# A change to a kernel

A Trainium2 kernel in raw Bass. Each change is traced through the code before it is run; then its result is given, and at the end why.

## The inputs

From the reference program:

~~~python
kernel_name = 'mk_conv_seq_d2_conv_nchw512_3c52a3'
~~~

The reference program's inputs, by name, type and shape:

~~~text
x: float32 [8, 512, 32, 32]
L0_conv_gn_scale: float32 [512]
L0_conv_gn_bias: float32 [512]
L0_conv_qkv_w: float32 [1536, 512]
L0_conv_qkv_b: float32 [1536]
L0_conv_proj_w: float32 [512, 512]
L0_conv_proj_b: float32 [512]
L1_conv_Wq: float32 [64, 512]
L1_conv_bq: float32 [64]
L1_conv_Wk: float32 [64, 512]
L1_conv_bk: float32 [64]
L1_conv_Wv: float32 [512, 512]
L1_conv_bv: float32 [512]
L1_conv_gamma: float32 [1]
~~~

## The kernel

This version passes the check below. Parts that the changes do not touch are left out, as marked.

~~~python
from contextlib import ExitStack
import concourse.bass as bass
from concourse import mybir
F32 = mybir.dt.float32
F32R = mybir.dt.float32r
I32 = mybir.dt.int32
ALU = mybir.AluOpType
ACT = mybir.ActivationFunctionType
AX_X = mybir.AxisListType.X
P = 128
B, C, N = 8, 512, 1024
KC = C // P
BANK = 512
HALVES = N // BANK
HEADS, HD = 8, 64
PAIRS = HEADS // 2
QT = N // P
KT = N // P
UNIT = 4
UQ = UNIT * P // 2
GROUP = 16
DQK = 64
EPS = 1e-5
S_BANK, T_BANK, O_BANK = 0, 4, 6
QK_ITEMS = 2 * PAIRS * HALVES
V_ITEMS = N // P
PJ_ITEMS = KC * HALVES
STEPS = HEADS * QT
UNITS = STEPS // UNIT
def layer0(nc, x, w_qkv, w_proj, gn_scale, gn_bias, b_qk, b_v, b_proj, eye, x1_dram):
    q_dram = [nc.dram_tensor(f"q_{p}_scratch", (C, N), F32, kind="Internal").ap() for p in ("hi", "lo")]
    k_dram = [nc.dram_tensor(f"k_{p}_scratch", (C, N), F32, kind="Internal").ap() for p in ("hi", "lo")]
    v_dram = nc.dram_tensor("v_scratch", (HEADS, N, HD), F32, kind="Internal").ap()
    with ExitStack() as ctx:
        def sb(name, shape, dt=F32):
            return ctx.enter_context(nc.sbuf_tensor(name, shape, dt))
        def sem(name):
            return ctx.enter_context(nc.semaphore(name))
        ps = ctx.enter_context(nc.psum_tensor("ps0", [P, 8, BANK], F32))
        wq = [sb(f"wqkv_{p}", [P, KC, 3 * C], F32R) for p in ("hi", "lo")]
        wp = [sb(f"wproj_{p}", [P, KC, C], F32R) for p in ("hi", "lo")]
        ho = [sb(f"ho_{p}", [P, KC, N], F32R) for p in ("hi", "lo")]
        q_st = sb("q_st", [P, 2, N], F32R)
        k_hh = sb("k_hh", [P, 2, N], F32R)
        k_ll = sb("k_ll", [P, 2, N], F32R)
# ... lines 46 to 48 left out
        qk_stage = [sb(f"qk_stage_{p}", [P, 2, BANK], F32R) for p in ("hi", "lo")]
        v_stage = sb("v_stage", [P, 2, BANK])
        xb = sb("xb", [P, KC, N])
# ... lines 52 to 55 left out
        bv_row = sb("bv_row", [P, C])
# ... lines 57 to 65 left out
        gn = sb("gn", [P, 64])
        bqk_sb, scale_sb, bias_sb, bproj_sb = par[:, 0:8], par[:, 8:12], par[:, 12:16], par[:, 16:20]
        consts_in = sem("consts_in")
        w_in = [sem(f"w_in_{i}") for i in range(4)]
        x_in = sem("x_in")
        w_hi_done = sem("w_hi_done")
        w_lo_done = sem("w_lo_done")
        setup_done = sem("setup_done")
        gn_chain = sem("gn_chain")
        gn_done = sem("gn_done")
        h_hi_done = sem("h_hi_done")
        h_lo_done = sem("h_lo_done")
        qkv_ready = sem("qkv_ready")
        qk_hi_done = sem("qk_hi_done")
        qk_lo_done = sem("qk_lo_done")
        v_done = sem("v_done")
        qk_stored = [sem(f"qk_stored_{i}") for i in range(2)]
        v_stored = [sem(f"v_stored_{i}") for i in range(2)]
        qk_loaded = [sem(f"qk_loaded_{i}") for i in range(2)]
# ... lines 85 to 96 left out
        o_done = sem("o_done")
        o_moved = [sem(f"o_moved_{i}") for i in range(2)]
        xr_in = sem("xr_in")
        pj_most = sem("pj_most")
        pj_ready = sem("pj_ready")
        pj_done = sem("pj_done")
        x1_stored = sem("x1_stored")
# ... lines 104 to 106 left out
        res = pt[:, 0, :, :].rearrange("p k n -> p (k n)").rearrange("p (j n) -> p j n", n=BANK)
        def x_tiles(b):
            return x[b].rearrange("(k p) n -> p k n", p=P)
        def starts(b, pair):
            return b * STEPS + pair * 2 * QT, b * UNITS + pair * 4
        def over_pairs(eng, b, body):
            body(*starts(b, 0), None, 0, True, False)
            with eng.Fori(0, PAIRS - 2) as middle:
                body(*starts(b, middle + 1), b * UNITS + middle * 4 + 2, middle + 1, False, False)
            body(*starts(b, PAIRS - 1), b * UNITS + (PAIRS - 2) * 4 + 2, PAIRS - 1, False, True)
        with nc.Block() as block:
            @block.sync
            def _(sp):
                sp.dma_start(xb[:], x_tiles(0)).then_inc(x_in, 16)
                sp.dma_start(ident[:], eye).then_inc(consts_in, 16)
                sp.dma_start(bqk_sb, b_qk).then_inc(consts_in, 16)
                sp.dma_start(scale_sb, gn_scale).then_inc(consts_in, 16)
                sp.dma_start(bias_sb, gn_bias).then_inc(consts_in, 16)
                sp.dma_start(bproj_sb, b_proj).then_inc(consts_in, 16)
                sp.dma_start(bv_row[:], b_v.broadcast_to([P, C])).then_inc(consts_in, 16)
                for block_of in range(4):
                    src = w_proj if block_of == 3 else w_qkv[:, block_of * C:(block_of + 1) * C]
                    sp.dma_start(w_raw[block_of], src.rearrange("(k p) o -> p k o", p=P)).then_inc(w_in[block_of], 16)
                def load_stacks(rows, e):
                    lo, hi = slice(0, HD), slice(HD, P)
                    for dst, src in ((q_st[lo, e, :], q_dram[0]), (q_st[hi, e, :], q_dram[1]),
                                     (k_hh[lo, e, :], k_dram[0]), (k_hh[hi, e, :], k_dram[0]),
                                     (k_ll[lo, e, :], k_dram[1]), (k_ll[hi, e, :], k_dram[1])):
                        sp.dma_start(dst.bitcast(F32), src[rows, :]).then_inc(qk_loaded[e], 16)
                def load_v(head, e):
                    sp.dma_start(v_sb[:, e, :, :], v_dram[head].rearrange("(t p) d -> p t d", p=P)).then_inc(v_loaded[e], 16)
                with sp.Fori(0, B) as b:
                    for i in range(QK_ITEMS):
                        tile, half = i // 2, i % 2
                        pair, dst = tile // 2, (q_dram, k_dram)[tile % 2]
                        sp.wait_ge(qk_lo_done, b * QK_ITEMS + i + 1)
                        for part in range(2):
                            sp.dma_start(dst[part][pair * P:(pair + 1) * P, half * BANK:(half + 1) * BANK],
                                         qk_stage[part][:, i % 2, :].bitcast(F32)).then_inc(qk_stored[i % 2], 16)
                        if i == 5:
                            for slot in range(2):
                                sp.wait_ge(qk_stored[slot], b * 16 * QK_ITEMS + 64)
                            for e in range(2):
                                load_stacks(slice(e * HD, (e + 1) * HD), e)
                    sp.wait_ge(h_lo_done, b * KC + KC)
                    sp.dma_start(xb[:], x_tiles((b + 1) % B)).then_inc(x_in, 16)
                    for i in range(V_ITEMS):
                        sp.wait_ge(v_done, b * V_ITEMS + i + 1)
                        sp.dma_start(v_dram[:, i * P:(i + 1) * P, :].rearrange("h p d -> p h d"),
                                     v_stage[:, i % 2, :].rearrange("p (h d) -> p h d", h=HEADS)).then_inc(v_stored[i % 2], 16)
                    v_count = sp.to_reg(b * 8 * V_ITEMS + 8 * V_ITEMS)
                    qk_count = sp.to_reg(b * 16 * QK_ITEMS + 16 * QK_ITEMS)
                    for slot in range(2):
                        sp.wait_ge(v_stored[slot], v_count)
                        sp.wait_ge(qk_stored[slot], qk_count)
                    for e in range(2):
                        load_v(e, e)
                    with sp.Fori(0, PAIRS - 1) as pair:
                        for e in range(2):
                            head = pair * 2 + 2 + e
                            rows = bass.ds(head * HD, HD)
                            scores_of = sp.to_reg(b * STEPS + pair * 2 * QT + (e + 1) * QT)
                            values_of = sp.to_reg(b * UNITS + pair * 4 + (e + 1) * 2)
                            sp.wait_ge(s_ready, scores_of)
                            load_stacks(rows, e)
                            sp.wait_ge(pv_ready, values_of)
                            load_v(head, e)
                    tiles = x_tiles(b)
                    sp.wait_ge(pv_ready, b * UNITS + UNITS - 1)
                    sp.dma_start(res.rearrange("p j n -> p (j n)").rearrange("p (k n) -> p k n", k=KC), tiles).then_inc(xr_in, 16)
            @block.gpsimd
            def _(pool):
                def move_unit(u, slot, head_pair, e, half):
                    if slot is not None:
                        pool.wait_ge(o_done, u + 1)
                    for part in range(2):
                        for c in range(2):
                            dst = ho[part][e * HD:(e + 1) * HD, bass.ds(head_pair, 1),
                                           half * BANK + c * UQ:half * BANK + (c + 1) * UQ]
                            src = o_stage[c * HD:(c + 1) * HD, slot, part:part + 1, :]
                            pool.dma_start(dst.bitcast(F32), src.bitcast(F32)).then_inc(o_moved[slot], 16)
                with pool.Fori(0, B) as b:
                    with pool.Fori(0, PAIRS) as pair:
                        for k in range(4):
                            move_unit(b * UNITS + pair * 4 + k, k % 2, pair, k // 2, k % 2)
                    for j in range(PJ_ITEMS):
                        o, half = j // 2, j % 2
                        pool.wait_ge(pj_done, b * PJ_ITEMS + j + 1)
                        pool.dma_start(x1_dram[b, o * P:(o + 1) * P, half * BANK:(half + 1) * BANK],
                                       res[:, j, :]).then_inc(x1_stored, 16)
                pool.wait_ge(x1_stored, B * PJ_ITEMS * 16)
            @block.scalar
            def _(act):
                def weights_hi(i):
                    act.wait_ge(w_in[i], 16)
                    nc.scalar.activation(w_parts[0][i], w_raw[i], ACT.Copy, scale=HD ** -0.5 if i == 0 else 1.0
                                         ).then_inc(w_hi_done, 1)
                def exp(s, t, u_par):
                    act.wait_ge(max_done, s + 1)
                    nc.scalar.activation(pr[:, t % 2, :],
                                         ps[:, S_BANK + 2 * (t % 2):S_BANK + 2 * (t % 2) + 2, :].rearrange("p a n -> p (a n)"),
                                         ACT.Exp, bias=neg_max[:, t % 4:t % 4 + 1], scale=1.0,
                                         accum_out=row_sum[:, u_par, t % UNIT:t % UNIT + 1]).then_inc(exp_done, 1)
                def bc_copy(u, par):
                    act.wait_ge(pv_ready, u + 1)
                    nc.scalar.activation(r_bc[:, par, :], ps[:, O_BANK + par, UQ:2 * UQ], ACT.Copy).then_inc(bc_done, 1)
                def pair_steps(s0, u0, back, pair, first, last):
                    for i in range(2 * QT):
                        act.wait_ge(t_ready, 2 * s0 + 2 * i + 1)
                        nc.scalar.activation(pt[:, (i // UNIT) % 2, 0:4, (i % UNIT) * P:(i % UNIT + 1) * P],
                                             ps[:, T_BANK, :].rearrange("p (k q) -> p k q", k=4), ACT.Copy).then_inc(t_act, 1)
                        if i % UNIT == UNIT - 1 and not (first and i < UNIT):
                            bc_copy(u0 + i // UNIT - 1, (i // UNIT - 1) % 2)
                        if not (last and i == 2 * QT - 1):
                            exp(s0 + i + 1, (i + 1) % QT, ((i + 1) // UNIT) % 2)
                def split_hi(b, k):
                    act.wait_ge(gn_done, b * KC + k + 1)
                    nc.scalar.activation(ho[0][:, k, :], xb[:, k, :], ACT.Identity, bias=bias_sb[:, k:k + 1],
                                         scale=1.0).then_inc(h_hi_done, 1)
                weights_hi(0)
                weights_hi(1)
                for k in range(KC):
                    split_hi(0, k)
                weights_hi(2)
                weights_hi(3)
                with act.Fori(0, B) as b:
                    for i in range(QK_ITEMS):
                        tile = i // 2
                        col = (tile % 2) * 4 + tile // 2
                        act.wait_ge(qkv_ready, b * (QK_ITEMS + V_ITEMS) + i + 1)
                        if i >= 2:
                            act.wait_ge(qk_stored[i % 2], b * 16 * QK_ITEMS + (i // 2) * 32)
                        nc.scalar.activation(qk_stage[0][:, i % 2, :], ps[:, S_BANK + i % 4, :], ACT.Identity,
                                             bias=bqk_sb[:, col:col + 1], scale=1.0).then_inc(qk_hi_done, 1)
                    exp(b * STEPS, 0, 0)
                    over_pairs(act, b, pair_steps)
                    bc_copy(b * UNITS + UNITS - 1, 1)
                    act.wait_ge(pj_most, b + 1)
                    for k in range(KC - 1):
                        split_hi(b + 1, k)
                    act.wait_ge(pj_ready, b * PJ_ITEMS + PJ_ITEMS)
                    split_hi(b + 1, KC - 1)
            @block.vector
            def _(dve):
                def weights_lo(i):
                    dve.wait_ge(w_hi_done, i + 1)
                    if i == 0:
                        last = nc.vector.scalar_tensor_tensor(w_parts[1][i], w_raw[i], HD ** -0.5, w_parts[0][i].bitcast(F32),
                                                              ALU.mult, ALU.subtract)
                    else:
                        last = nc.vector.tensor_tensor(w_parts[1][i], w_raw[i], w_parts[0][i].bitcast(F32), ALU.subtract)
                    last.then_inc(w_lo_done, 1)
                NEWTON = 4
                GN_LINKS = 16 + 3 * NEWTON
                sv = st[:].rearrange("p (s c) -> p s c", s=2)
                means = stt[:, 0:32].rearrange("p (g c) -> p g c", c=GROUP)
                sq3 = sq[:].rearrange("p (g c) -> p g c", c=GROUP)
                group_mean = gs[:, 2:4].unsqueeze(2).broadcast_to([P, 2, GROUP])
                var, root, tmp = gs[:, 4:6], gs[:, 6:8], gs[:, 8:10]
                def norm_stats(b, k, half):
                    if k == 0 and half == 0:
                        dve.wait_ge(x_in, b * 16 + 16)
                    last = nc.vector.bn_stats(bn6[:, k, half, :], xb[:, k, half * BANK:(half + 1) * BANK])
                    if k == KC - 1 and half == 1:
                        last.then_inc(gn_chain, 1)
                def norm_chain(b, part):
                    done = [(0, 6, 10, 12 + 3 * (NEWTON - 2), 12 + 3 * NEWTON)[part]]
                    def wait():
                        done[0] += 1
                        dve.wait_ge(gn_chain, b * GN_LINKS + done[0])
# ... lines 277 to 302 left out
                    if part in (2, 3):
# ... lines 304 to 309 left out
                        for _ in range(2 if part == 3 else NEWTON - 2):
                            wait()
                            nc.vector.tensor_tensor(tmp, root, root, ALU.mult).then_inc(gn_chain, 1)
                            wait()
                            nc.vector.tensor_tensor(tmp, tmp, var, ALU.mult).then_inc(gn_chain, 1)
                            wait()
                            nc.vector.scalar_tensor_tensor(root, tmp, 1.5, root, ALU.add, ALU.mult).then_inc(gn_chain, 1)
                    if part == 4:
                        wait()
                        nc.vector.tensor_copy(means, group_mean)
                        nc.vector.tensor_copy(stt[:, 32:64].rearrange("p (g c) -> p g c", c=GROUP),
                                              root.unsqueeze(2).broadcast_to([P, 2, GROUP])).then_inc(gn_chain, 1)
                        wait()
                        nc.vector.transpose(gn[:], stt[:]).then_inc(gn_chain, 1)
                        wait()
                        nc.vector.tensor_tensor(gn[:, 32:32 + KC], gn[:, 32:32 + KC], scale_sb, ALU.mult).then_inc(gn_chain, 1)
                        wait()
                def norm_apply(k):
                    nc.vector.tensor_scalar(xb[:, k, :], xb[:, k, :], gn[:, k:k + 1], gn[:, 32 + k:33 + k],
                                            ALU.subtract, ALU.mult).then_inc(gn_done, 1)
                def row_max(s, t):
                    dve.wait_ge(s_ready, s + 1)
                    nc.vector.tensor_reduce(neg_max[:, t % 4:t % 4 + 1],
                                            ps[:, S_BANK + 2 * (t % 2):S_BANK + 2 * (t % 2) + 2, :].rearrange("p a n -> p (a n)"),
                                            AX_X, ALU.max, negate=True).then_inc(max_done, 1)
                def inverse_sums(s, u, par):
# ... lines 336 to 339 left out
                    nc.vector.tensor_copy(r_rep[:].rearrange("p j (c d) -> p j c d", c=2),
                                          rv.unsqueeze(3).broadcast_to([P, 2, 2, HD])).then_inc(rep_done, 1)
                def unit_out(u, par, wait_stage, k_stage):
                    dve.wait_ge(bc_done, u + 1)
# ... lines 344 to 351 left out
                def pair_steps(s0, u0, back, pair, first, last):
                    for i in range(2 * QT):
# ... lines 354 to 363 left out
                                unit_out(u0 + k - 1, (k - 1) % 2, not (first and k <= 2),
                                         (u0 + former if first else back + 2 + former) * 32)
                        if last:
                            if i < 2 * KC:
                                norm_stats(b_next, i // 2, i % 2)
                            elif i < 2 * KC + 5:
                                norm_chain(b_next, i - 2 * KC)
                            elif i < 2 * QT - 1:
                                norm_apply(i - 2 * KC - 5)
                            else:
                                norm_apply(2)
                                norm_apply(3)
                def split_lo(b, k):
                    dve.wait_ge(h_hi_done, b * KC + k + 1)
                    nc.vector.scalar_tensor_tensor(ho[1][:, k, :], xb[:, k, :], bias_sb[:, k:k + 1], ho[0][:, k, :].bitcast(F32),
                                                   ALU.add, ALU.subtract).then_inc(h_lo_done, 1)
                def project_out(b, j):
                    dve.wait_ge(pj_ready, b * PJ_ITEMS + j + 1)
                    nc.vector.scalar_tensor_tensor(res[:, j, :], ps[:, j, :], bproj_sb[:, j // 2:j // 2 + 1], res[:, j, :],
                                                   ALU.add, ALU.add).then_inc(pj_done, 1)
                dve.wait_ge(consts_in, 96)
                nc.vector.tensor_scalar(par[:, 0:4], par[:, 0:4], HD ** -0.5, None, ALU.mult).then_inc(setup_done, 1)
                for k in range(KC):
                    for half in range(HALVES):
                        norm_stats(0, k, half)
                for part in range(5):
                    norm_chain(0, part)
                for k in range(KC):
                    norm_apply(k)
                dve.wait_ge(setup_done, 1)
                weights_lo(0)
                weights_lo(1)
                for k in range(KC):
                    split_lo(0, k)
                weights_lo(2)
                weights_lo(3)
                with dve.Fori(0, B) as b:
                    b_next = b + 1
                    for i in range(QK_ITEMS):
                        tile = i // 2
                        col = (tile % 2) * 4 + tile // 2
                        dve.wait_ge(qk_hi_done, b * QK_ITEMS + i + 1)
                        nc.vector.scalar_tensor_tensor(qk_stage[1][:, i % 2, :], ps[:, S_BANK + i % 4, :], bqk_sb[:, col:col + 1],
                                                       qk_stage[0][:, i % 2, :].bitcast(F32), ALU.add, ALU.subtract
                                                       ).then_inc(qk_lo_done, 1)
                    row_max(b * STEPS, 0)
                    for i in range(V_ITEMS):
                        dve.wait_ge(qkv_ready, b * (QK_ITEMS + V_ITEMS) + QK_ITEMS + i + 1)
                        if i >= 2:
                            dve.wait_ge(v_stored[i % 2], b * V_ITEMS * 8 + (i // 2) * 16)
                        nc.vector.tensor_tensor(v_stage[:, i % 2, :], ps[:, O_BANK + i % 2, :], bv_row[:], ALU.add).then_inc(v_done, 1)
                    for slot in range(2):
                        dve.wait_ge(v_stored[slot], b * V_ITEMS * 8 + V_ITEMS * 8)
                    over_pairs(dve, b, pair_steps)
                    unit_out(b * UNITS + UNITS - 1, 1, True, (b * UNITS + UNITS - 2) * 32)
# ... lines 419 to 424 left out
                    for j in range(4, PJ_ITEMS):
                        project_out(b, j)
                    dve.wait_ge(x1_stored, b * PJ_ITEMS * 16 + PJ_ITEMS * 16)
            @block.tensor
            def _(pe):
                THREE = ((0, 0), (0, 1), (1, 0))
                def scores(s, e, t):
                    for half in range(HALVES):
                        for n, k_parts in enumerate((k_hh, k_ll)):
                            last = nc.tensor.matmul(ps[:, S_BANK + 2 * (t % 2) + half, :], q_st[:, e, t * P:(t + 1) * P],
                                                    k_parts[:, e, half * BANK:(half + 1) * BANK], start=(n == 0), stop=(n == 1))
                    last.then_inc(s_ready, 1)
                def transposes(t):
                    for j in range(2):
                        for k in range(4):
                            last = nc.tensor.transpose(ps[:, T_BANK + j, k * P:(k + 1) * P],
                                                       pr[:, t % 2, (4 * j + k) * P:(4 * j + k + 1) * P], ident[:])
                        last.then_inc(t_ready, 1)
                def sums_across(par):
                    for j in range(2):
                        last = nc.tensor.transpose(ps[:, O_BANK + par, UQ + j * P:UQ + (j + 1) * P], r_rep[:, j, :], ident[:])
                    last.then_inc(pv_ready, 1)
                def values(par, e, k_tiles):
                    for k in k_tiles:
                        for c in range(2):
                            nc.tensor.matmul(ps[c * HD:(c + 1) * HD, O_BANK + par, 0:UQ], v_sb[:, e, k, :],
                                                    pt[:, par, k, c * UQ:(c + 1) * UQ], start=(k == 0), stop=(k == KT - 1))
                def pair_steps(s0, u0, back, pair, first, last):
                    for i in range(2 * QT):
# ... lines 454 to 462 left out
                        if not (first and i < UNIT):
                            k = i // UNIT - 1
                            if i % UNIT == 0:
# ... lines 466 to 468 left out
                                if not (first and k < 2):
                                    pe.wait_ge(o_done, u0 + k - 1 if first else back + k + 1)
                            values(k % 2, (k // 2) % 2, range(2 * (i % UNIT), 2 * (i % UNIT) + 2))
                            if i % UNIT == UNIT - 1:
# ... lines 473 to 475 left out
                        if not (first and i == 0):
                            pe.wait_ge(t_act, s0 + i)
                            pe.wait_ge(t_dve, s0 + i)
                        transposes(i % QT)
                def head_loads(s0, d):
                    return (s0 + 2 * QT * (d // 2)) // (2 * QT) + 1
                pe.wait_ge(w_lo_done, 2)
                with pe.Fori(0, B) as b:
                    for i in range(QK_ITEMS):
                        tile, half = i // 2, i % 2
                        col = ((tile % 2) * 4 + tile // 2) * P
                        if i >= 4:
                            pe.wait_ge(qk_lo_done, b * QK_ITEMS + i - 3)
                        for k in range(KC):
                            if i == 0:
                                pe.wait_ge(h_lo_done, b * KC + k + 1)
                            for n, (w, h) in enumerate(THREE):
                                last = nc.tensor.matmul(ps[:, S_BANK + i % 4, :], wq[w][:, k, col:col + P],
                                                        ho[h][:, k, half * BANK:(half + 1) * BANK],
                                                        start=(k == 0 and n == 0), stop=(k == KC - 1 and n == 2))
                        last.then_inc(qkv_ready, 1)
                    pe.wait_ge(qk_loaded[0], (b * PAIRS + 1) * 96)
                    pe.wait_ge(qk_lo_done, b * QK_ITEMS + QK_ITEMS)
                    scores(b * STEPS, 0, 0)
                    pe.wait_ge(w_lo_done, 4)
                    for i in range(V_ITEMS):
                        if i >= 2:
                            pe.wait_ge(v_done, b * V_ITEMS + i - 1)
                        for k in range(KC):
                            for n, (h, w) in enumerate(THREE):
                                last = nc.tensor.matmul(ps[:, O_BANK + i % 2, :], ho[h][:, k, i * P:(i + 1) * P],
                                                        wq[w][:, k, 2 * C:3 * C],
                                                        start=(k == 0 and n == 0), stop=(k == KC - 1 and n == 2))
                        last.then_inc(qkv_ready, 1)
                    over_pairs(pe, b, pair_steps)
                    pe.wait_ge(t_act, b * STEPS + STEPS)
                    pe.wait_ge(t_dve, b * STEPS + STEPS)
                    pe.wait_ge(o_done, b * UNITS + UNITS - 2)
                    values(1, 1, range(KT))
                    pe.wait_ge(rep_done, b * UNITS + UNITS)
                    sums_across(1)
                    for part, ks in ((0, range(0, KC - 1)), (1, range(KC - 1, KC))):
                        for slot in range(2):
                            pe.wait_ge(o_moved[slot], (b * UNITS + (UNITS - 4 if part == 0 else UNITS)) * 32)
                        for j in range(PJ_ITEMS):
                            o, half = j // 2, j % 2
                            if part == 0 and j == 6:
                                pe.wait_ge(o_done, b * UNITS + UNITS)
                            for k in ks:
                                for n, (w, h) in enumerate(THREE):
                                    last = nc.tensor.matmul(ps[:, j, :], wp[w][:, k, o * P:(o + 1) * P],
                                                            ho[h][:, k, half * BANK:(half + 1) * BANK],
                                                            start=(k == 0 and n == 0), stop=(k == KC - 1 and n == 2))
                            if part == 1:
                                last.then_inc(pj_ready, 1)
                        if part == 0:
                            last.then_inc(pj_most, 1)
                    pe.wait_ge(pj_done, b * PJ_ITEMS + 4)
def layer1(nc, x1_dram, w_qk, w_v, b_qk, b_v, gamma, eye, out):
    L1_STEPS, L1_UNITS = QT, QT // UNIT
    with ExitStack() as ctx:
        def sb(name, shape, dt=F32):
            return ctx.enter_context(nc.sbuf_tensor(name, shape, dt))
        def sem(name):
            return ctx.enter_context(nc.semaphore(name))
        ps = ctx.enter_context(nc.psum_tensor("ps1", [P, 8, BANK], F32))
        wqk = [sb(f"wqk_{p}", [P, KC, P], F32R) for p in ("hi", "lo")]
        wv = [sb(f"wv_{p}", [P, KC, C], F32R) for p in ("hi", "lo")]
        x_sb = sb("x_sb", [P, KC, N])
        xs = [sb(f"xs_{p}", [P, KC, N], F32R) for p in ("hi", "lo")]
        qk = [sb(f"qk_{p}", [P, N], F32R) for p in ("hi", "lo")]
        q_st = sb("l1_q_st", [P, N], F32R)
        k_hh = sb("l1_k_hh", [P, N], F32R)
        k_ll = sb("l1_k_ll", [P, N], F32R)
        vt = [sb(f"vt_{p}", [P, KT, C], F32R) for p in ("hi", "lo")]
        v_tmp = sb("v_tmp", [P, 3, BANK])
        pt = [sb(f"l1_pt_{p}", [P, KT, UNIT * P], F32R) for p in ("hi", "lo")]
# ... lines 553 to 558 left out
        bv_row = sb("l1_bv_row", [P, C])
# ... lines 560 to 563 left out
        bqk_sb, gamma_sb = par[:, 0:1], par[:, 1:2]
        consts_in = sem("l1_consts_in")
        w_in = sem("l1_w_in")
        x_in = sem("l1_x_in")
        w_hi_done = sem("l1_w_hi_done")
        setup_done = sem("l1_setup_done")
# ... lines 570 to 573 left out
        qk_lo_done = sem("l1_qk_lo_done")
# ... lines 575 to 593 left out
        OUTS = L1_UNITS * KC
        def x_tiles(b):
            return x1_dram[b].rearrange("(k p) n -> p k n", p=P)
        with nc.Block() as block:
# ... lines 598 to 622 left out
            def _(pool):
                with pool.Fori(0, B) as b:
                    for j in range(OUTS):
                        half, c = j // KC, j % KC
                        pool.wait_ge(o_done, b * OUTS + j + 1)
                        pool.dma_start(out[b, c * P:(c + 1) * P, half * BANK:(half + 1) * BANK],
                                       o_sb[:, j % 2, :]).then_inc(out_stored[j % 2], 16)
                for slot in range(2):
                    pool.wait_ge(out_stored[slot], B * OUTS * 8)
# ... lines 632 to 637 left out
                def split_hi(b):
                    act.wait_ge(x_in, b * 16 + 16)
                    for k in range(KC):
                        nc.scalar.activation(xs[0][:, k, :], x_sb[:, k, :], ACT.Copy).then_inc(x_hi_done, 1)
                def exp(s, t):
                    act.wait_ge(max_done, s + 1)
                    nc.scalar.activation(pr[:, t % 2, :],
                                         ps[:, S_BANK + 2 * (t % 2):S_BANK + 2 * (t % 2) + 2, :].rearrange("p a n -> p (a n)"),
                                         ACT.Exp, bias=neg_max[:, t % 4:t % 4 + 1], scale=1.0,
                                         accum_out=row_sum[:, t // UNIT, t % UNIT:t % UNIT + 1]).then_inc(exp_done, 1)
# ... lines 648 to 675 left out
                def split_lo(b):
                    for k in range(KC):
                        dve.wait_ge(x_hi_done, b * KC + k + 1)
                        nc.vector.tensor_tensor(xs[1][:, k, :], x_sb[:, k, :], xs[0][:, k, :].bitcast(F32),
                                                ALU.subtract).then_inc(x_lo_done, 1)
                def row_max(s, t):
                    dve.wait_ge(s_ready, s + 1)
                    nc.vector.tensor_reduce(neg_max[:, t % 4:t % 4 + 1],
                                            ps[:, S_BANK + 2 * (t % 2):S_BANK + 2 * (t % 2) + 2, :].rearrange("p a n -> p (a n)"),
                                            AX_X, ALU.max, negate=True).then_inc(max_done, 1)
# ... lines 686 to 738 left out
            def _(pe):
                THREE = ((0, 0), (0, 1), (1, 0))
                def scores(t):
                    for half in range(HALVES):
                        for n, k_parts in enumerate((k_hh, k_ll)):
                            last = nc.tensor.matmul(ps[:, S_BANK + 2 * (t % 2) + half, :], q_st[:, t * P:(t + 1) * P],
                                                    k_parts[:, half * BANK:(half + 1) * BANK], start=(n == 0), stop=(n == 1))
                    last.then_inc(s_ready, 1)
# ... lines 747 to 808 left out
def pt_raw_qk(pr):
    return pr[:].rearrange("p a n -> p (a n)")[:, 0:KC * P].rearrange("p (k o) -> p k o", k=KC)
def build(nc, arrays):
    def dram_in(name):
        return nc.dram_tensor(name, arrays[name].shape, F32, kind="ExternalInput").ap()
    t = {name: dram_in(name) for name in arrays}
    out = nc.dram_tensor("out", (B, C, N), F32, kind="ExternalOutput").ap()
    x1 = nc.dram_tensor("x1_scratch", (B, C, N), F32, kind="Internal").ap()
# ... lines 817 to 823 left out
    def cols(a):
        return np.ascontiguousarray(np.asarray(a).reshape(-1, P).T)
# ... lines 826 to 847 left out
~~~

## The check

Each version is built for the chip and then run in the instruction-level simulator with its race detector on. The run must end, and the outputs must be finite and agree with the reference within bounds. A version can fail by a data race, a semaphore race, a deadlock, NaN or inf, wrong values, a read of memory that it has not written, or a refusal by the build. The simulator fills memory that was never written with NaN and refuses most reads of bytes that still belong to an earlier tile. The race detector takes semaphore waits and drains, with what follows from them, as order. Queue order serves between TensorE's matmuls and transposes, except in the row-tile case below; on another engine it does not order a compute instruction's write after an earlier compute instruction's read, whatever the distance. It also counts as data races, when nothing orders them, two engines on one PSUM bank and 32-partition quadrant, reads included; two matmuls from different row tiles of one tiling mode into one bank and quadrant; and two Pool instructions in which different Q7 cores both read or both write the same 16 partitions, the cores being counted from each operand's start partition. A wait on an engine's compute instruction covers its earlier compute instructions. Most reads of SBUF or PSUM bytes last written under another tensor's name are refused, padding included.

## Change 1, to the kernel above

~~~diff
--- before.py
+++ after.py
@@ -97,7 +97,7 @@
         o_done = sem("o_done")
         o_moved = [sem(f"o_moved_{i}") for i in range(2)]
         xr_in = sem("xr_in")
-        pj_most = sem("pj_most")
+        pj_read = sem("pj_read")
         pj_ready = sem("pj_ready")
         pj_done = sem("pj_done")
         x1_stored = sem("x1_stored")
@@ -114,6 +114,8 @@
             with eng.Fori(0, PAIRS - 2) as middle:
                 body(*starts(b, middle + 1), b * UNITS + middle * 4 + 2, middle + 1, False, False)
             body(*starts(b, PAIRS - 1), b * UNITS + (PAIRS - 2) * 4 + 2, PAIRS - 1, False, True)
+        NEWTON = 4
+        GN_LINKS = 16 + 3 * NEWTON
         with nc.Block() as block:
             @block.sync
             def _(sp):
@@ -124,18 +126,23 @@
                 sp.dma_start(bias_sb, gn_bias).then_inc(consts_in, 16)
                 sp.dma_start(bproj_sb, b_proj).then_inc(consts_in, 16)
                 sp.dma_start(bv_row[:], b_v.broadcast_to([P, C])).then_inc(consts_in, 16)
-                for block_of in range(4):
+                for block_of in (2, 0, 1, 3):
                     src = w_proj if block_of == 3 else w_qkv[:, block_of * C:(block_of + 1) * C]
                     sp.dma_start(w_raw[block_of], src.rearrange("(k p) o -> p k o", p=P)).then_inc(w_in[block_of], 16)
-                def load_stacks(rows, e):
+                def load_stack(rows, e, n):
                     lo, hi = slice(0, HD), slice(HD, P)
-                    for dst, src in ((q_st[lo, e, :], q_dram[0]), (q_st[hi, e, :], q_dram[1]),
-                                     (k_hh[lo, e, :], k_dram[0]), (k_hh[hi, e, :], k_dram[0]),
-                                     (k_ll[lo, e, :], k_dram[1]), (k_ll[hi, e, :], k_dram[1])):
-                        sp.dma_start(dst.bitcast(F32), src[rows, :]).then_inc(qk_loaded[e], 16)
+                    dst, src = ((q_st[lo, e, :], q_dram[0]), (q_st[hi, e, :], q_dram[1]),
+                                (k_hh[lo, e, :], k_dram[0]), (k_hh[hi, e, :], k_dram[0]),
+                                (k_ll[lo, e, :], k_dram[1]), (k_ll[hi, e, :], k_dram[1]))[n]
+                    sp.dma_start(dst.bitcast(F32), src[rows, :]).then_inc(qk_loaded[e], 16)
                 def load_v(head, e):
                     sp.dma_start(v_sb[:, e, :, :], v_dram[head].rearrange("(t p) d -> p t d", p=P)).then_inc(v_loaded[e], 16)
                 with sp.Fori(0, B) as b:
+                    for i in range(V_ITEMS):
+                        sp.wait_ge(v_done, b * V_ITEMS + i + 1)
+                        sp.dma_start(v_dram[:, i * P:(i + 1) * P, :].rearrange("h p d -> p h d"),
+                                     v_stage[:, i % 2, :].rearrange("p (h d) -> p h d", h=HEADS)).then_inc(v_stored[i % 2], 16)
+                    v_count = sp.to_reg(b * 8 * V_ITEMS + 8 * V_ITEMS)
                     for i in range(QK_ITEMS):
                         tile, half = i // 2, i % 2
                         pair, dst = tile // 2, (q_dram, k_dram)[tile % 2]
@@ -143,24 +150,24 @@
                         for part in range(2):
                             sp.dma_start(dst[part][pair * P:(pair + 1) * P, half * BANK:(half + 1) * BANK],
                                          qk_stage[part][:, i % 2, :].bitcast(F32)).then_inc(qk_stored[i % 2], 16)
-                        if i == 5:
-                            for slot in range(2):
-                                sp.wait_ge(qk_stored[slot], b * 16 * QK_ITEMS + 64)
-                            for e in range(2):
-                                load_stacks(slice(e * HD, (e + 1) * HD), e)
-                    sp.wait_ge(h_lo_done, b * KC + KC)
-                    sp.dma_start(xb[:], x_tiles((b + 1) % B)).then_inc(x_in, 16)
-                    for i in range(V_ITEMS):
-                        sp.wait_ge(v_done, b * V_ITEMS + i + 1)
-                        sp.dma_start(v_dram[:, i * P:(i + 1) * P, :].rearrange("h p d -> p h d"),
-                                     v_stage[:, i % 2, :].rearrange("p (h d) -> p h d", h=HEADS)).then_inc(v_stored[i % 2], 16)
-                    v_count = sp.to_reg(b * 8 * V_ITEMS + 8 * V_ITEMS)
+                        if i in (1, 2):
+                            if i == 1:
+                                for slot in range(2):
+                                    sp.wait_ge(v_stored[slot], v_count)
+                            load_v(i - 1, i - 1)
+                        if 5 <= i < 11:
+                            if i == 5:
+                                for slot in range(2):
+                                    sp.wait_ge(qk_stored[slot], b * 16 * QK_ITEMS + 64)
+                            load_stack(slice(0, HD), 0, i - 5)
+                    for n in range(6):
+                        load_stack(slice(HD, P), 1, n)
+                    h_count = sp.to_reg(b * KC + KC)
                     qk_count = sp.to_reg(b * 16 * QK_ITEMS + 16 * QK_ITEMS)
                     for slot in range(2):
-                        sp.wait_ge(v_stored[slot], v_count)
                         sp.wait_ge(qk_stored[slot], qk_count)
-                    for e in range(2):
-                        load_v(e, e)
+                    sp.wait_ge(h_lo_done, h_count)
+                    sp.dma_start(xb[:], x_tiles((b + 1) % B)).then_inc(x_in, 16)
                     with sp.Fori(0, PAIRS - 1) as pair:
                         for e in range(2):
                             head = pair * 2 + 2 + e
@@ -168,7 +175,8 @@
                             scores_of = sp.to_reg(b * STEPS + pair * 2 * QT + (e + 1) * QT)
                             values_of = sp.to_reg(b * UNITS + pair * 4 + (e + 1) * 2)
                             sp.wait_ge(s_ready, scores_of)
-                            load_stacks(rows, e)
+                            for n in range(6):
+                                load_stack(rows, e, n)
                             sp.wait_ge(pv_ready, values_of)
                             load_v(head, e)
                     tiles = x_tiles(b)
@@ -185,10 +193,18 @@
                                            half * BANK + c * UQ:half * BANK + (c + 1) * UQ]
                             src = o_stage[c * HD:(c + 1) * HD, slot, part:part + 1, :]
                             pool.dma_start(dst.bitcast(F32), src.bitcast(F32)).then_inc(o_moved[slot], 16)
+                def norm_apply(k):
+                    nc.gpsimd.tensor_scalar(xb[:, k, :], xb[:, k, :], gn[:, k:k + 1], gn[:, 32 + k:33 + k],
+                                            ALU.subtract, ALU.mult).then_inc(gn_done, 1)
+                pool.wait_ge(gn_chain, GN_LINKS)
+                for k in range(KC):
+                    norm_apply(k)
                 with pool.Fori(0, B) as b:
                     with pool.Fori(0, PAIRS) as pair:
                         for k in range(4):
                             move_unit(b * UNITS + pair * 4 + k, k % 2, pair, k // 2, k % 2)
+                    for k in range(KC):
+                        norm_apply(k)
                     for j in range(PJ_ITEMS):
                         o, half = j // 2, j % 2
                         pool.wait_ge(pj_done, b * PJ_ITEMS + j + 1)
@@ -223,41 +239,41 @@
                     act.wait_ge(gn_done, b * KC + k + 1)
                     nc.scalar.activation(ho[0][:, k, :], xb[:, k, :], ACT.Identity, bias=bias_sb[:, k:k + 1],
                                          scale=1.0).then_inc(h_hi_done, 1)
+                weights_hi(2)
+                for k in range(KC):
+                    split_hi(0, k)
                 weights_hi(0)
                 weights_hi(1)
-                for k in range(KC):
-                    split_hi(0, k)
-                weights_hi(2)
                 weights_hi(3)
                 with act.Fori(0, B) as b:
                     for i in range(QK_ITEMS):
                         tile = i // 2
                         col = (tile % 2) * 4 + tile // 2
-                        act.wait_ge(qkv_ready, b * (QK_ITEMS + V_ITEMS) + i + 1)
+                        if i == QK_ITEMS - 2:
+                            exp(b * STEPS, 0, 0)
+                        act.wait_ge(qkv_ready, b * (QK_ITEMS + V_ITEMS) + V_ITEMS + i + 1)
                         if i >= 2:
                             act.wait_ge(qk_stored[i % 2], b * 16 * QK_ITEMS + (i // 2) * 32)
-                        nc.scalar.activation(qk_stage[0][:, i % 2, :], ps[:, S_BANK + i % 4, :], ACT.Identity,
+                        nc.scalar.activation(qk_stage[0][:, i % 2, :], ps[:, i % 8, :], ACT.Identity,
                                              bias=bqk_sb[:, col:col + 1], scale=1.0).then_inc(qk_hi_done, 1)
-                    exp(b * STEPS, 0, 0)
                     over_pairs(act, b, pair_steps)
                     bc_copy(b * UNITS + UNITS - 1, 1)
-                    act.wait_ge(pj_most, b + 1)
-                    for k in range(KC - 1):
+                    for k in range(KC):
+                        if k < KC - 1:
+                            act.wait_ge(pj_read, b * (KC - 1) + k + 1)
+                        else:
+                            act.wait_ge(pj_ready, b * PJ_ITEMS + PJ_ITEMS)
                         split_hi(b + 1, k)
-                    act.wait_ge(pj_ready, b * PJ_ITEMS + PJ_ITEMS)
-                    split_hi(b + 1, KC - 1)
             @block.vector
             def _(dve):
                 def weights_lo(i):
-                    dve.wait_ge(w_hi_done, i + 1)
+                    dve.wait_ge(w_hi_done, (2, 3, 1, 4)[i])
                     if i == 0:
                         last = nc.vector.scalar_tensor_tensor(w_parts[1][i], w_raw[i], HD ** -0.5, w_parts[0][i].bitcast(F32),
                                                               ALU.mult, ALU.subtract)
                     else:
                         last = nc.vector.tensor_tensor(w_parts[1][i], w_raw[i], w_parts[0][i].bitcast(F32), ALU.subtract)
                     last.then_inc(w_lo_done, 1)
-                NEWTON = 4
-                GN_LINKS = 16 + 3 * NEWTON
                 sv = st[:].rearrange("p (s c) -> p s c", s=2)
                 means = stt[:, 0:32].rearrange("p (g c) -> p g c", c=GROUP)
                 sq3 = sq[:].rearrange("p (g c) -> p g c", c=GROUP)
@@ -323,10 +339,6 @@
                         nc.vector.transpose(gn[:], stt[:]).then_inc(gn_chain, 1)
                         wait()
                         nc.vector.tensor_tensor(gn[:, 32:32 + KC], gn[:, 32:32 + KC], scale_sb, ALU.mult).then_inc(gn_chain, 1)
-                        wait()
-                def norm_apply(k):
-                    nc.vector.tensor_scalar(xb[:, k, :], xb[:, k, :], gn[:, k:k + 1], gn[:, 32 + k:33 + k],
-                                            ALU.subtract, ALU.mult).then_inc(gn_done, 1)
                 def row_max(s, t):
                     dve.wait_ge(s_ready, s + 1)
                     nc.vector.tensor_reduce(neg_max[:, t % 4:t % 4 + 1],
@@ -364,15 +376,12 @@
                                 unit_out(u0 + k - 1, (k - 1) % 2, not (first and k <= 2),
                                          (u0 + former if first else back + 2 + former) * 32)
                         if last:
-                            if i < 2 * KC:
-                                norm_stats(b_next, i // 2, i % 2)
-                            elif i < 2 * KC + 5:
-                                norm_chain(b_next, i - 2 * KC)
-                            elif i < 2 * QT - 1:
-                                norm_apply(i - 2 * KC - 5)
-                            else:
-                                norm_apply(2)
-                                norm_apply(3)
+                            if i % UNIT != UNIT - 1 or i == 2 * QT - 1:
+                                piece = i - i // UNIT
+                                if piece < 2 * KC:
+                                    norm_stats(b_next, piece // 2, piece % 2)
+                                else:
+                                    norm_chain(b_next, piece - 2 * KC)
                 def split_lo(b, k):
                     dve.wait_ge(h_hi_done, b * KC + k + 1)
                     nc.vector.scalar_tensor_tensor(ho[1][:, k, :], xb[:, k, :], bias_sb[:, k:k + 1], ho[0][:, k, :].bitcast(F32),
@@ -388,30 +397,29 @@
                         norm_stats(0, k, half)
                 for part in range(5):
                     norm_chain(0, part)
+                dve.wait_ge(setup_done, 1)
+                weights_lo(2)
                 for k in range(KC):
-                    norm_apply(k)
-                dve.wait_ge(setup_done, 1)
+                    split_lo(0, k)
                 weights_lo(0)
                 weights_lo(1)
-                for k in range(KC):
-                    split_lo(0, k)
-                weights_lo(2)
                 weights_lo(3)
                 with dve.Fori(0, B) as b:
                     b_next = b + 1
+                    for i in range(V_ITEMS):
+                        dve.wait_ge(qkv_ready, b * (QK_ITEMS + V_ITEMS) + i + 1)
+                        if i >= 2:
+                            dve.wait_ge(v_stored[i % 2], b * V_ITEMS * 8 + (i // 2) * 16)
+                        nc.vector.tensor_tensor(v_stage[:, i % 2, :], ps[:, i % 4, :], bv_row[:], ALU.add).then_inc(v_done, 1)
                     for i in range(QK_ITEMS):
                         tile = i // 2
                         col = (tile % 2) * 4 + tile // 2
+                        if i == QK_ITEMS - 2:
+                            row_max(b * STEPS, 0)
                         dve.wait_ge(qk_hi_done, b * QK_ITEMS + i + 1)
-                        nc.vector.scalar_tensor_tensor(qk_stage[1][:, i % 2, :], ps[:, S_BANK + i % 4, :], bqk_sb[:, col:col + 1],
+                        nc.vector.scalar_tensor_tensor(qk_stage[1][:, i % 2, :], ps[:, i % 8, :], bqk_sb[:, col:col + 1],
                                                        qk_stage[0][:, i % 2, :].bitcast(F32), ALU.add, ALU.subtract
                                                        ).then_inc(qk_lo_done, 1)
-                    row_max(b * STEPS, 0)
-                    for i in range(V_ITEMS):
-                        dve.wait_ge(qkv_ready, b * (QK_ITEMS + V_ITEMS) + QK_ITEMS + i + 1)
-                        if i >= 2:
-                            dve.wait_ge(v_stored[i % 2], b * V_ITEMS * 8 + (i // 2) * 16)
-                        nc.vector.tensor_tensor(v_stage[:, i % 2, :], ps[:, O_BANK + i % 2, :], bv_row[:], ALU.add).then_inc(v_done, 1)
                     for slot in range(2):
                         dve.wait_ge(v_stored[slot], b * V_ITEMS * 8 + V_ITEMS * 8)
                     over_pairs(dve, b, pair_steps)
@@ -476,37 +484,46 @@
                         if not (first and i == 0):
                             pe.wait_ge(t_act, s0 + i)
                             pe.wait_ge(t_dve, s0 + i)
+                        if first and i == 0:
+                            pe.wait_ge(qk_lo_done, b * QK_ITEMS + 14)
                         transposes(i % QT)
+                        if first and i == 0:
+                            pe.wait_ge(qk_lo_done, b * QK_ITEMS + 16)
                 def head_loads(s0, d):
                     return (s0 + 2 * QT * (d // 2)) // (2 * QT) + 1
-                pe.wait_ge(w_lo_done, 2)
+                pe.wait_ge(w_lo_done, 1)
                 with pe.Fori(0, B) as b:
+                    for i in range(V_ITEMS):
+                        if i >= 4:
+                            pe.wait_ge(v_done, b * V_ITEMS + i - 3)
+                        for k in range(KC):
+                            if i == 0:
+                                pe.wait_ge(h_lo_done, b * KC + k + 1)
+                            for n, (h, w) in enumerate(THREE):
+                                last = nc.tensor.matmul(ps[:, i % 4, :], ho[h][:, k, i * P:(i + 1) * P],
+                                                        wq[w][:, k, 2 * C:3 * C],
+                                                        start=(k == 0 and n == 0), stop=(k == KC - 1 and n == 2))
+                        last.then_inc(qkv_ready, 1)
+                    pe.wait_ge(w_lo_done, 3)
                     for i in range(QK_ITEMS):
                         tile, half = i // 2, i % 2
                         col = ((tile % 2) * 4 + tile // 2) * P
-                        if i >= 4:
-                            pe.wait_ge(qk_lo_done, b * QK_ITEMS + i - 3)
+                        if i < 4:
+                            pe.wait_ge(v_done, b * V_ITEMS + 5 + i)
+                        if i >= 8:
+                            pe.wait_ge(qk_lo_done, b * QK_ITEMS + i - 7)
+                        if i == QK_ITEMS - 2:
+                            pe.wait_ge(qk_lo_done, b * QK_ITEMS + 10)
+                            pe.wait_ge(qk_loaded[0], (b * PAIRS + 1) * 96)
+                            scores(b * STEPS, 0, 0)
                         for k in range(KC):
-                            if i == 0:
-                                pe.wait_ge(h_lo_done, b * KC + k + 1)
                             for n, (w, h) in enumerate(THREE):
-                                last = nc.tensor.matmul(ps[:, S_BANK + i % 4, :], wq[w][:, k, col:col + P],
+                                last = nc.tensor.matmul(ps[:, i % 8, :], wq[w][:, k, col:col + P],
                                                         ho[h][:, k, half * BANK:(half + 1) * BANK],
                                                         start=(k == 0 and n == 0), stop=(k == KC - 1 and n == 2))
                         last.then_inc(qkv_ready, 1)
-                    pe.wait_ge(qk_loaded[0], (b * PAIRS + 1) * 96)
-                    pe.wait_ge(qk_lo_done, b * QK_ITEMS + QK_ITEMS)
-                    scores(b * STEPS, 0, 0)
                     pe.wait_ge(w_lo_done, 4)
-                    for i in range(V_ITEMS):
-                        if i >= 2:
-                            pe.wait_ge(v_done, b * V_ITEMS + i - 1)
-                        for k in range(KC):
-                            for n, (h, w) in enumerate(THREE):
-                                last = nc.tensor.matmul(ps[:, O_BANK + i % 2, :], ho[h][:, k, i * P:(i + 1) * P],
-                                                        wq[w][:, k, 2 * C:3 * C],
-                                                        start=(k == 0 and n == 0), stop=(k == KC - 1 and n == 2))
-                        last.then_inc(qkv_ready, 1)
+                    pe.wait_ge(qk_lo_done, b * QK_ITEMS + 12)
                     over_pairs(pe, b, pair_steps)
                     pe.wait_ge(t_act, b * STEPS + STEPS)
                     pe.wait_ge(t_dve, b * STEPS + STEPS)
@@ -514,23 +531,22 @@
                     values(1, 1, range(KT))
                     pe.wait_ge(rep_done, b * UNITS + UNITS)
                     sums_across(1)
-                    for part, ks in ((0, range(0, KC - 1)), (1, range(KC - 1, KC))):
+                    for k in range(KC):
                         for slot in range(2):
-                            pe.wait_ge(o_moved[slot], (b * UNITS + (UNITS - 4 if part == 0 else UNITS)) * 32)
+                            pe.wait_ge(o_moved[slot], (b * UNITS + 4 * (k + 1)) * 32)
                         for j in range(PJ_ITEMS):
                             o, half = j // 2, j % 2
-                            if part == 0 and j == 6:
+                            if k == 0 and j == 6:
                                 pe.wait_ge(o_done, b * UNITS + UNITS)
-                            for k in ks:
-                                for n, (w, h) in enumerate(THREE):
-                                    last = nc.tensor.matmul(ps[:, j, :], wp[w][:, k, o * P:(o + 1) * P],
-                                                            ho[h][:, k, half * BANK:(half + 1) * BANK],
-                                                            start=(k == 0 and n == 0), stop=(k == KC - 1 and n == 2))
-                            if part == 1:
+                            for n, (w, h) in enumerate(THREE):
+                                last = nc.tensor.matmul(ps[:, j, :], wp[w][:, k, o * P:(o + 1) * P],
+                                                        ho[h][:, k, half * BANK:(half + 1) * BANK],
+                                                        start=(k == 0 and n == 0), stop=(k == KC - 1 and n == 2))
+                            if k == KC - 1:
                                 last.then_inc(pj_ready, 1)
-                        if part == 0:
-                            last.then_inc(pj_most, 1)
-                    pe.wait_ge(pj_done, b * PJ_ITEMS + 4)
+                        if k < KC - 1:
+                            last.then_inc(pj_read, 1)
+                    pe.wait_ge(pj_done, b * PJ_ITEMS + 1)
 def layer1(nc, x1_dram, w_qk, w_v, b_qk, b_v, gamma, eye, out):
     L1_STEPS, L1_UNITS = QT, QT // UNIT
     with ExitStack() as ctx:
~~~

### Trace

1. The hunks in order.
 - `pj_most` becomes `pj_read`. `NEWTON` and `GN_LINKS` move outward.
 - SP: weight load order (2, 0, 1, 3). Stacks load singly. V stores come before QK stores. `load_v`, `load_stack` and the `xb` reload are re-placed.
 - Pool: takes over `norm_apply` (`xb`, `gn`, `gn_done`).
 - ACT: weights 2, then splits, then 0, 1, 3. QK items read bank i % 8. First `exp` sits before item 14. In the loop, splits k = 0..2 wait on `pj_read` and k = 3 on `pj_ready`.
 - DVE: `weights_lo` counts, a trailing chain wait removed, norm pieces respaced, V before QK, `row_max` before item 14.
 - PE: V in banks 0–3, QK in banks 0–7, early `scores`, new `qk_lo_done` waits, projection looped by k, last `pj_done` wait 4 → 1.

2. Weights. ACT produces 2, 0, 1, 3, so `w_hi_done` is 1, 2, 3, 4 for them. `(2, 3, 1, 4)[i]` gives block 0→2, 1→3, 2→1, 3→4. DVE finishes lo parts in the same order. PE waits 1 before V, which reads columns of block 2, then 3 before QK, which needs blocks 0 and 1. The wait for 4 precedes the projection. The counts agree.

3. Prologue norm on Pool. Part 4 starts at 12 + 12 = 24, its waits are 25, 26, 27, and the last `tensor_tensor` makes 28 = `GN_LINKS`. `pool.wait_ge(gn_chain, GN_LINKS)` therefore covers the finished `gn` and all `bn_stats` reads of `xb`. ACT's `bias_sb` read follows DVE's `consts_in` wait through gn_chain and gn_done. DVE's `split_lo` reads `xb` after `h_hi_done`, which follows `gn_done`. The removed wait served DVE's own read of `gn`, and that reader has left DVE. The operands are SBUF F32 with `[P, 1]` scalars; GpSimd has no PSUM operand here. All start at partition 0, so each Q7 core stays on its own partitions.

4. In-loop norm has no printed gn wait: what orders it? With `last`, the slots are i = 0, 1, 2, 4, 5, 6, 8, 9, 10, 12, 13, 14, 15. `piece` is 0..11 for the first twelve, and 15 − 3 = 12 for i = 15. Thus stats take 0–7 and chain parts 0–4 take 8–12, all 13 once each. DVE then runs `unit_out(b * UNITS + UNITS - 1, ...)`. Pool's last `move_unit` waits `o_done` at b·16 + 16. The `o_done` increment is in the unprinted part of `unit_out`, a DVE routine; a wait on it covers the earlier chain. The norms follow that wait. The next overwrite of `gn` is ordered through gn_done, ACT and `h_hi_done`.

5. `xb` reload. SP waits `h_lo_done` at b·4 + 4, now after all QK stores. That covers DVE's reads, ACT's through `h_hi_done`, and Pool's writes through `gn_done`. `norm_stats` for b_next waits `x_in` (b + 1)·16 + 16. Could SP stall before this load? Its preceding waits in the trip are on stores, V and QK progress, and `h_lo_done`. For ACT's items 0 and 1 of the next batch, which have no `qk_stored` wait, the preceding `qk_count` wait reaches ACT through this load, DVE and Pool.

6. V phase, banks 0–3. Item 4 in bank 0 waits `v_done` 1, item 7 waits 4. DVE's adds wait `qkv_ready` i + 1 and read bank i % 4. QK counts start after the eight V counts, and ACT adds `V_ITEMS`. Stores give 4·16 = 64 per slot, equal to `v_count`; staging reuse waits (i // 2)·16. `load_v` follows both slot waits at i = 1. Previous reads of `v_sb` are ordered by PE's later `qkv_ready` and `qk_lo_done`.

7. QK phase, banks 0–7. Items 0–3 wait `v_done` 5..8, the V reads of those banks. Items 4–7 use banks 4–7, last read by `project_out` 4–7 of the previous batch; these precede V adds on DVE, so `v_done` covers them. Item 8 waits `qk_lo_done` 1, and item 15 waits 8. Each lo read follows the ACT read of the same bank through `qk_hi_done`.

8. Early scores. At i = 14, `qk_lo_done` 10 frees banks 0 and 1 from items 8 and 9. `qk_loaded[0]` needs 6·16 = 96. SP issues those six at i = 5..10, requiring at most `qk_lo_done` 11, while PE has already issued items through 13. The wait of 64 per `qk_stored` slot covers items 0–3, which are pair 0's q and k. Item 4 cannot fill that count early: ACT waits 64 before refilling slot 0. ACT and DVE both place the score work before item 14; PE issued scores before item 14. No cycle forms.

9. Entry to the pairs. `qk_lo_done` 12 frees banks 2 and 3 for the next scores. Before transposes into banks 4 and 5, the wait for 14 covers items 12 and 13. The wait for 16 frees 6 and 7 before values. ACT item 14 needs no transpose copy, since over_pairs follows it. The name `b` is in the PE function's closure and is bound before the call. PE lines 454–462 are unprinted.

10. Projection. Each unit's four DMAs give 64 on its slot, so four units per pair give 128 per slot: 4(k + 1)·32 matches k = 0..3. Later moves in a slot follow that slot's earlier completion as `unit_out` is called with the `o_moved` threshold. Groups for eight j lie in eight banks, each started at k = 0, n = 0 and continued for later k. The Trainium skill's PSUM page says `first_mm` clears only its own bank, so the interleaving keeps sums. Banks 6 and 7 are guarded by `o_done` at j = 6; banks 4 and 5 by `t_act` and `t_dve`.

11. Splits of the next batch. ACT waits b·3 + k + 1 for k = 0..2, after PE's eight j for that k. PE matmuls complete in program order by the TensorE page of the Trainium skill, so the increment on the last one suffices. k = 3 waits all eight `pj_ready`. DVE's lo writes follow `h_hi_done`.

12. Does `pj_done` + 1 free too little? V item 0 writes bank 0 only, freed by j = 0. Items 1–3 need `project_out` 1–3. Item 0 also waits `h_lo_done` through KC before it ends. DVE lines 419–424 are unprinted: they hold the loop's splits and the first four projections, with `range(4, PJ_ITEMS)` printed after them. If the last split follows projection 3, its count covers banks 1–3. The printed break of the projection loop at 4 agrees with that order but does not prove it.

13. Forecast. No printed line gives a certain fault. The riskiest new accesses are the unguarded-looking Pool read of `gn`, closed by `pool.wait_ge(o_done, u + 1)`, and V item 1 on bank 1, closed by item 0's `h_lo_done` wait given the order in the unprinted lines. A pass is the likelier result; a PSUM bank race there is the leading alternative.

Verdict before the run: it passes the check (chance of passing: 82 in 100).

### Result

The version passed the check.

## Why change 1 passed

A near version failed with a data race:

~~~text
RaceCondition: Single-core race (core 0)
READ(gn) without proper synchronization with prior op WRITE(gn) which is DVE instruction #41, but this READ is only synchronized with DVE instructions through #40.
Prior Instruction I-1191 : DVE TensorTensor wait:S[gn_chain]>=27 out=[dt.float32@gn_set+32:[[64, 128], [1, 4]]] in=[dt.float32@gn_set+32:[[64, 128], [1, 4]], dt.float32@par_set+8:[[20, 128], [1, 4]]] op=AluOpType.mult  update:S[gn_chain]++1
[cut]
~~~

From that version to this one:

~~~diff
--- before.py
+++ after.py
@@ -116,5 +116,5 @@
             body(*starts(b, PAIRS - 1), b * UNITS + (PAIRS - 2) * 4 + 2, PAIRS - 1, False, True)
         NEWTON = 4
-        GN_LINKS = 15 + 3 * NEWTON
+        GN_LINKS = 16 + 3 * NEWTON
         with nc.Block() as block:
             @block.sync
@@ -165,8 +165,8 @@
                     h_count = sp.to_reg(b * KC + KC)
                     qk_count = sp.to_reg(b * 16 * QK_ITEMS + 16 * QK_ITEMS)
+                    for slot in range(2):
+                        sp.wait_ge(qk_stored[slot], qk_count)
                     sp.wait_ge(h_lo_done, h_count)
                     sp.dma_start(xb[:], x_tiles((b + 1) % B)).then_inc(x_in, 16)
-                    for slot in range(2):
-                        sp.wait_ge(qk_stored[slot], qk_count)
                     with sp.Fori(0, PAIRS - 1) as pair:
                         for e in range(2):
@@ -194,11 +194,10 @@
                             src = o_stage[c * HD:(c + 1) * HD, slot, part:part + 1, :]
                             pool.dma_start(dst.bitcast(F32), src.bitcast(F32)).then_inc(o_moved[slot], 16)
-                def norm_apply(b, k):
-                    if k == 0:
-                        pool.wait_ge(gn_chain, b * GN_LINKS + GN_LINKS)
+                def norm_apply(k):
                     nc.gpsimd.tensor_scalar(xb[:, k, :], xb[:, k, :], gn[:, k:k + 1], gn[:, 32 + k:33 + k],
                                             ALU.subtract, ALU.mult).then_inc(gn_done, 1)
+                pool.wait_ge(gn_chain, GN_LINKS)
                 for k in range(KC):
-                    norm_apply(0, k)
+                    norm_apply(k)
                 with pool.Fori(0, B) as b:
                     with pool.Fori(0, PAIRS) as pair:
@@ -206,5 +205,5 @@
                             move_unit(b * UNITS + pair * 4 + k, k % 2, pair, k // 2, k % 2)
                     for k in range(KC):
-                        norm_apply(b + 1, k)
+                        norm_apply(k)
                     for j in range(PJ_ITEMS):
                         o, half = j // 2, j % 2
~~~

The new cross-engine read is Pool's `norm_apply`, which reads `gn` just after DVE finishes writing it. In `norm_chain` part 4 the counter starts at 12 + 12 = 24, and the waits are for 25, 26 and 27. The closing `tensor_tensor` on `gn[:, 32:32 + KC]` starts at 27 and raises `gn_chain` to 28. `pool.wait_ge(gn_chain, GN_LINKS)` with `16 + 3 * NEWTON` waits for that 28.

The near version had `15 + 3 * NEWTON`, so Pool waited for 27, the value at which the closing multiply may only begin. The message names the write: `wait:S[gn_chain]>=27`, DVE instruction #41, with the read synchronized only through #40. The reader is not printed; it is likely the prologue's `norm_apply(0, k)`. The deciding rule, from the code and the message, is that a reader must be ordered after the last writer, and that a wait on the chain's own count shows this only from the value posted by the last writer.

Before the change, `norm_apply` ran on DVE behind a trailing `wait()` for 28. In the loop, this version has no direct `gn_chain` wait. The last `pool.wait_ge(o_done, u + 1)`, for b·16 + 16, stands ahead of the norms, and DVE calls that `unit_out` after the chain. The `o_done` increment itself is left out. The same short constant would also shift DVE's `b * GN_LINKS` thresholds on later trips; not run.

On a chip. No chip run of this version is shown, and a pass in the simulator leaves that open.

The trace in hindsight. The forecast was right. Step 3 decided it: the count to 28 is exactly what the near version missed by one. Step 4 closed the in-loop read through `o_done`, resting on the left-out increment in `unit_out`. Step 9 left PE lines unprinted, and step 12 guessed at left-out DVE lines for the order of the last split and projections 1 to 3. The pass settles its doubt about a race on banks 1 to 3 for the checker, without showing which unseen line does it.

To carry over. When the last consumer of a semaphore-counted chain moves to another engine, recount the chain through its final increment and check that the new wait equals that total, not the value on which the last writer starts.
